# Overlapping the tail of the graph/attention tile phase with the start of the expert phase, with index constants built on the vector engine and some scalar and vector work reordered

A Trainium2 kernel in raw Bass, reviewed for correctness before it was run.

## The reference

~~~python
import numpy as np
import jax
import jax.numpy as jnp
def _softmax(x, axis=-1):
    return jax.nn.softmax(x, axis=axis)
def _gelu(x):
    return jax.nn.gelu(x, approximate=True)
def _silu(x):
    return jax.nn.silu(x)
def _sigmoid(x):
    return jax.nn.sigmoid(x)
def _layernorm(x, axis=-1, eps=1e-05):
    m = jnp.mean(x, axis=axis, keepdims=True)
    v = jnp.var(x, axis=axis, keepdims=True)
    return (x - m) / jnp.sqrt(v + eps)
def _scatter_add(tgt, idx, src, axis=0):
    return tgt.at[idx].add(src)
def _segment_sum(src, seg, n):
    return jax.ops.segment_sum(src, seg, n)
kernel_name = 'mk_gps_d1_gnn_r8_d6d706'
def setup_inputs(seed: int=0):
    np.random.seed(seed)
    _w = jnp.asarray
    def _rec_inputs():
        import jax
        import jax.numpy as jnp
        _gk = jax.random.key(seed)
        x = -0.0002117 + 1 * jax.random.normal(jax.random.fold_in(_gk, 1), (1250, 512), jnp.float32)
        _s = jax.random.randint(jax.random.fold_in(_gk, 2), (10000,), 0, 1250, jnp.int32)
        _d = jax.random.randint(jax.random.fold_in(_gk, 3), (10000,), 0, 1250, jnp.int32)
        _loop = jnp.arange(1250, dtype=jnp.int32)
        src = jnp.concatenate([_s, _d, _loop])
        dst = jnp.concatenate([_d, _s, _loop])
        _o = jnp.argsort(dst, stable=True)
        src = src[_o]
        dst = dst[_o]
        return (x, src, dst)
    x, src, dst = _rec_inputs()
    def _L0_gnn_setup():
        import jax, jax.numpy as jnp
        import numpy as np
        N_NODES = 6250
        N_EDGES = 187500
        D = 512
        LN_EPS = 1e-05
        def _layer_norm(x, gamma, beta):
            mu = jnp.mean(x, axis=-1, keepdims=True)
            var = jnp.mean(jnp.square(x - mu), axis=-1, keepdims=True)
            return (x - mu) * jax.lax.rsqrt(var + LN_EPS) * gamma + beta
        key = jax.random.key(seed)
        ks = jax.random.split(key, 8)
        scale = 1.0 / np.sqrt(D)
        return {'node_feature': jax.random.normal(ks[0], (N_NODES, D), dtype=jnp.float32), 'edge_index': jax.random.randint(ks[1], (2, N_EDGES), 0, N_NODES, dtype=jnp.int32), 'W_l': jax.random.uniform(ks[2], (D, D), jnp.float32, -scale, scale), 'b_l': jnp.zeros((D,), jnp.float32), 'W_r': jax.random.uniform(ks[3], (D, D), jnp.float32, -scale, scale), 'gamma': jnp.ones((D,), jnp.float32), 'beta': jnp.zeros((D,), jnp.float32)}
    _L0_gnn_all = _L0_gnn_setup()
    _L0_gnn_in = {k: v for k, v in _L0_gnn_all.items() if k in ('W_l', 'b_l', 'W_r', 'gamma', 'beta')}
    del _L0_gnn_all
    def _L0_mix_setup():
        import jax, jax.numpy as jnp
        import numpy as np
        NUM_HEADS = 16
        EPS = 1e-15
        key = jax.random.key(seed)
        k1, k2, k3, k4 = jax.random.split(key, 4)
        B, N, C = (4, 2048, 512)
        x = jax.random.normal(k1, (B, N, C), dtype=jnp.float32)
        qkv_weight = jax.random.normal(k2, (3 * C, C), dtype=jnp.float32) * 0.02
        proj_weight = jax.random.normal(k3, (C, C), dtype=jnp.float32) * 0.02
        proj_bias = jax.random.normal(k4, (C,), dtype=jnp.float32) * 0.02
        return {'x': x, 'qkv_weight': qkv_weight, 'proj_weight': proj_weight, 'proj_bias': proj_bias}
    _L0_mix_all = _L0_mix_setup()
    _L0_mix_in = {k: v for k, v in _L0_mix_all.items() if k in ('qkv_weight', 'proj_weight', 'proj_bias')}
    del _L0_mix_all
    def _L0_ffn_setup():
        import jax, jax.numpy as jnp
        import numpy as np
        B, S, D, O = (1, 256, 512, 512)
        H, QD, K, PK = (8, 256, 16, 256)
        N = PK * PK
        HALF = QD // 2
        def _l2norm(x):
            n = jnp.sqrt(jnp.sum(x * x, axis=-1, keepdims=True))
            return x / jnp.maximum(n, 1e-12)
        key = jax.random.key(seed)
        ks = jax.random.split(key, 9)
        return {'hidden_states': jax.random.normal(ks[0], (B, S, D), jnp.float32), 'Wq': jax.random.normal(ks[1], (H * QD, D), jnp.float32) * 0.02, 'bq': jnp.zeros((H * QD,), jnp.float32), 'ln_g': jnp.ones((QD,), jnp.float32), 'ln_b': jnp.zeros((QD,), jnp.float32), 'keys0': jax.random.normal(ks[2], (PK, HALF), jnp.float32) * 0.02, 'keys1': jax.random.normal(ks[3], (PK, HALF), jnp.float32) * 0.02, 'expert_down': jax.random.normal(ks[4], (N, D), jnp.float32) * 0.02, 'expert_up': jax.random.normal(ks[5], (N, O), jnp.float32) * 0.02}
    _L0_ffn_all = _L0_ffn_setup()
    _L0_ffn_in = {k: v for k, v in _L0_ffn_all.items() if k in ('Wq', 'bq', 'ln_g', 'ln_b', 'keys0', 'keys1', 'expert_down', 'expert_up')}
    del _L0_ffn_all
    return {'x': x, 'src': src, 'dst': dst, 'L0_gnn_W_l': _L0_gnn_in['W_l'], 'L0_gnn_b_l': _L0_gnn_in['b_l'], 'L0_gnn_W_r': _L0_gnn_in['W_r'], 'L0_gnn_gamma': _L0_gnn_in['gamma'], 'L0_gnn_beta': _L0_gnn_in['beta'], 'L0_mix_qkv_weight': _L0_mix_in['qkv_weight'], 'L0_mix_proj_weight': _L0_mix_in['proj_weight'], 'L0_mix_proj_bias': _L0_mix_in['proj_bias'], 'L0_ffn_Wq': _L0_ffn_in['Wq'], 'L0_ffn_bq': _L0_ffn_in['bq'], 'L0_ffn_ln_g': _L0_ffn_in['ln_g'], 'L0_ffn_ln_b': _L0_ffn_in['ln_b'], 'L0_ffn_keys0': _L0_ffn_in['keys0'], 'L0_ffn_keys1': _L0_ffn_in['keys1'], 'L0_ffn_expert_down': _L0_ffn_in['expert_down'], 'L0_ffn_expert_up': _L0_ffn_in['expert_up']}
def reference(x, src, dst, L0_gnn_W_l, L0_gnn_b_l, L0_gnn_W_r, L0_gnn_gamma, L0_gnn_beta, L0_mix_qkv_weight, L0_mix_proj_weight, L0_mix_proj_bias, L0_ffn_Wq, L0_ffn_bq, L0_ffn_ln_g, L0_ffn_ln_b, L0_ffn_keys0, L0_ffn_keys1, L0_ffn_expert_down, L0_ffn_expert_up):
    import jax
    import jax.numpy as jnp
    def _L0_gnn_ref(node_feature, edge_index, W_l, b_l, W_r, gamma, beta):
        import jax, jax.numpy as jnp
        import numpy as np
        N_NODES = 6250
        N_EDGES = 187500
        D = 512
        LN_EPS = 1e-05
        def _layer_norm(x, gamma, beta):
            mu = jnp.mean(x, axis=-1, keepdims=True)
            var = jnp.mean(jnp.square(x - mu), axis=-1, keepdims=True)
            return (x - mu) * jax.lax.rsqrt(var + LN_EPS) * gamma + beta
        n = node_feature.shape[0]
        residual = node_feature
        h = _layer_norm(node_feature, gamma, beta)
        src, dst = (edge_index[0], edge_index[1])
        summed = jax.ops.segment_sum(h[src], dst, num_segments=n)
        cnt = jax.ops.segment_sum(jnp.ones((src.shape[0],), h.dtype), dst, num_segments=n)
        mean = summed / jnp.maximum(cnt, 1.0)[:, None]
        out = mean @ W_l.T + b_l + h @ W_r.T
        out = jax.nn.relu(out)
        return out + residual
    def _L0_mix_ref(x, qkv_weight, proj_weight, proj_bias):
        import jax, jax.numpy as jnp
        import numpy as np
        NUM_HEADS = 16
        EPS = 1e-15
        B, N, C = x.shape
        H = NUM_HEADS
        D = C // H
        qkv = (x @ qkv_weight.T).reshape(B, N, 3, C)
        q = jax.nn.relu(qkv[:, :, 0]).reshape(B, N, H, D)
        k = jax.nn.relu(qkv[:, :, 1]).reshape(B, N, H, D)
        v = qkv[:, :, 2].reshape(B, N, H, D)
        qf = q.astype(jnp.float32)
        kf = k.astype(jnp.float32)
        vf = v.astype(jnp.float32)
        v_pad = jnp.concatenate([vf, jnp.ones_like(vf[..., :1])], axis=-1)
        vk = jnp.einsum('bnhc,bnhd->bhcd', v_pad, kf)
        vk_q = jnp.einsum('bnhd,bhcd->bnhc', qf, vk)
        proj_input = (vk_q[..., :-1] / (vk_q[..., -1:] + EPS)).astype(x.dtype).reshape(B, N, C)
        return proj_input @ proj_weight.T + proj_bias
    def _L0_ffn_ref(hidden_states, Wq, bq, ln_g, ln_b, keys0, keys1, expert_down, expert_up):
        import jax, jax.numpy as jnp
        import numpy as np
        B, S, D, O = (1, 256, 512, 512)
        H, QD, K, PK = (8, 256, 16, 256)
        N = PK * PK
        HALF = QD // 2
        def _l2norm(x):
            n = jnp.sqrt(jnp.sum(x * x, axis=-1, keepdims=True))
            return x / jnp.maximum(n, 1e-12)
        b, s, d = hidden_states.shape
        q = (hidden_states @ Wq.T + bq).reshape(b, s, H, QD)
        mu = jnp.mean(q, axis=-1, keepdims=True)
        var = jnp.mean((q - mu) ** 2, axis=-1, keepdims=True)
        q = (q - mu) / jnp.sqrt(var + 1e-05) * ln_g + ln_b
        q0, q1 = (q[..., :HALF], q[..., HALF:])
        s0 = jnp.einsum('bshq,eq->bshe', _l2norm(q0), _l2norm(keys0))
        s1 = jnp.einsum('bshq,eq->bshe', _l2norm(q1), _l2norm(keys1))
        sc0, ix0 = jax.lax.top_k(s0, K)
        sc1, ix1 = jax.lax.top_k(s1, K)
        cs = (sc0[..., :, None] + sc1[..., None, :]).reshape(b, s, H, K * K)
        ci = (ix0[..., :, None] + ix1[..., None, :]).reshape(b, s, H, K * K)
        fs, pos = jax.lax.top_k(cs, K)
        fi = jnp.take_along_axis(ci, pos, axis=-1)
        w = jax.nn.softmax(fs, axis=-1)
        down = expert_down[fi]
        up = expert_up[fi]
        inner = jnp.einsum('bsd,bshkd->bshk', hidden_states, down)
        act = jax.nn.gelu(inner, approximate=False)
        out = jnp.einsum('bshk,bshko->bso', act * w, up)
        return out
    edge_index = jnp.stack([src, dst])
    xn = _layernorm(x, axis=-1)
    x = x + _L0_gnn_ref(xn, edge_index, L0_gnn_W_l, L0_gnn_b_l, L0_gnn_W_r, L0_gnn_gamma, L0_gnn_beta) + _L0_mix_ref(xn[None], L0_mix_qkv_weight, L0_mix_proj_weight, L0_mix_proj_bias)[0]
    x = x + _L0_ffn_ref(_layernorm(x, axis=-1)[None], L0_ffn_Wq, L0_ffn_bq, L0_ffn_ln_g, L0_ffn_ln_b, L0_ffn_keys0, L0_ffn_keys1, L0_ffn_expert_down, L0_ffn_expert_up)[0]
    return x
_drawn_inputs = setup_inputs
def setup_inputs(seed=0):
    import zlib
    import numpy as np
    out = dict(_drawn_inputs(seed))
    spreads = {'L0_gnn_b_l': (0.0, 0.1),
     'L0_gnn_gamma': (1.0, 0.2),
     'L0_gnn_beta': (0.0, 0.278),
     'L0_ffn_bq': (0.0, 0.8),
     'L0_ffn_ln_g': (1.0, 0.6),
     'L0_ffn_ln_b': (0.0, 0.8)}
    factors = {'L0_mix_qkv_weight': 8.0,
     'L0_mix_proj_weight': 8.0,
     'L0_mix_proj_bias': 6.161,
     'L0_ffn_Wq': 8.0,
     'L0_ffn_keys0': 8.0,
     'L0_ffn_keys1': 8.0,
     'L0_ffn_expert_down': 8.0,
     'L0_ffn_expert_up': 8.0}
    for name, (base, spread) in spreads.items():
        noise = np.random.default_rng([zlib.crc32(name.encode()), seed]).standard_normal(out[name].shape)
        drawn = base * np.exp(spread * noise) if base else spread * noise
        out[name] = jnp.asarray(drawn.astype(out[name].dtype))
    for name, factor in factors.items():
        out[name] = (out[name] * factor).astype(out[name].dtype)
    return out
~~~

## The kernel before

This version passed the check below.

Parts that the change does not touch are left out, as marked.

~~~python
from contextlib import ExitStack
import concourse.bass as bass
from concourse import mybir
def build(nc, x, src, dst, W_l, b_l, W_r, gamma, beta, qkv_w, proj_w, proj_b,
          Wq, bq, ln_g, ln_b, keys0, keys1, e_down, e_up, out):
    dt = mybir.dt
    F32, F16, BF16, I32, U32 = dt.float32, dt.float16, dt.bfloat16, dt.int32, dt.uint32
    ALU = mybir.AluOpType
    ACT = mybir.ActivationFunctionType
    AX = mybir.AxisListType
    ds = bass.ds
    N, D = x.shape
    T = 125
    NT = N // T
    KC = D // 128
    E = src.shape[0]
    NC = E // T
    CH = NC // 2
    AB = 418
    AW = 3 * AB
    EPS = 1e-5
    EPS_DEN = 1e-15
    H, QD = 8, 256
    TK = 16
    NK = keys0.shape[0]
    ROWS = [TK // (i + 1) for i in range(TK)]
    OFF = [sum(ROWS[:i]) for i in range(TK)]
    C = sum(ROWS)
    PAIRS = ((0, 1), (1, 2), (2, 3), (3, 4), (4, 5), (5, 8), (8, 16))
    RING = 4
    LO, HI = 64, 8
    TP = 126
    WSCALE = 1024.0
    LOWEST = -3.0e38
    LEAST_NORM = 1e-12
    ctx = ExitStack()
    with ctx:
        def sb(name, shape, dtype=F32):
            return ctx.enter_context(nc.sbuf_tensor(name, shape, dtype))
        def sem(name):
            return ctx.enter_context(nc.semaphore(name))
        ps = ctx.enter_context(nc.psum_tensor("ps", [128, 8, 512], F32))
# ... lines 43 to 49 left out
        P = arena[0:T, 0:5120].rearrange("p (t d) -> p t d", d=D)
        R = arena[0:T, 5120:10240].rearrange("p (t d) -> p t d", d=D)
# ... lines 52 to 74 left out
        wlim = win[:, 1204:1244].rearrange("p (s m) -> p s m", s=4)
        ov = arena[0:1, 0:1700].rearrange("p (m c) -> p m c", c=NC)
        ov2 = arena[0:1, 1700:3400].rearrange("p (m c) -> p m c", c=NC)
        ring_end = 15240 + RING * AW
        S1 = arena[0:T, 15240:ring_end].bitcast(F16).rearrange("p (s u n) -> p s u n", s=RING, u=2)
        D1 = arena[0:T, ring_end:ring_end + RING * 128].bitcast(F16).rearrange("p (s u n) -> p s u n", s=RING, u=2)
        meanS = arena[0:T, 21280:21792]
        projS = arena[0:T, 21792:22304]
        qh = arena[0:T, 0:2048]
        sc = arena[0:T, 2048:6144].rearrange("p (h f e) -> p h f e", h=H, f=2)
        sc2 = arena[0:T, 6144:6656].rearrange("p (f e) -> p f e", f=2)
        eq = arena[0:T, 6656:9856].bitcast(F16).rearrange("p (h c r) -> p h c r", h=H, r=TK)
        cirep = arena[0:T, 9856:13056].bitcast(F16).rearrange("p (h c r) -> p h c r", h=H, r=TK)
        Lh = arena[:, 13056:17088].bitcast(F16).rearrange("p (q t) -> p q t", t=TP)
        iotaL = arena[:, 17088:21120].bitcast(F16).rearrange("p (q t) -> p q t", t=TP)
        Hh = arena[:, 21120:22632].bitcast(F16).rearrange("p (s q t) -> p s q t", s=3, t=TP)
        iotaH = iotaL[:, 0:HI, :]
        gelu2 = arena[:, 22632:24440].rearrange("p (s w) -> p s w", s=2)[:, :, 0:4 * T]
        iotaC = arena[0:T, 23136:23536].bitcast(F16).rearrange("p (c r) -> p c r", r=TK)
        ident = sb("ident", [128, 128])
        ones = sb("ones", [128, 1])
        zero16 = sb("zero16", [1, 512], F16)
        iotaN = sb("iotaN", [T, AW], F16)
        ecol = sb("ecol", [T, 3 * NC])
        ends = sb("ends", [CH, 4])
        bounds = sb("bounds", [1, 3, NT], I32)
        side = sb("side", [128, 3760])
        As = side[0:T, AW:2 * AW]
        AT = side[0:T, 2 * AW:2 * AW + NT * T].rearrange("p (s t) -> p s t", s=NT)
        y = side[0:T, 0:512]
        vT = side[:, 512:1012].rearrange("p (f h t) -> p f h t", f=2, h=2)
        v2 = side[:, 1012:1512].rearrange("p (f h t) -> p f h t", f=2, h=2)
        top = side[0:T, 1512:1768].rearrange("p (f h r) -> p f h r", f=2, h=H)
        topi = side[0:T, 1768:2024].bitcast(U32).rearrange("p (f h r) -> p f h r", f=2, h=H)
        topif = side[0:T, 2024:2280].rearrange("p (f h r) -> p f h r", f=2, h=H)
        cs = side[0:T, 2280:2680].rearrange("p (h c) -> p h c", h=H)
        ci = side[0:T, 2680:3080].rearrange("p (h c) -> p h c", h=H)
        lo_i = side[:, 3180:3430].bitcast(I32).rearrange("p (s t) -> p s t", s=2)
        lo16, hi16, wh16, wl16 = (side[:, 3430 + 63 * n:3493 + 63 * n].bitcast(F16) for n in range(4))
        posf = side[0:T, 3682:3746].bitcast(F16).rearrange("p (h r) -> p h r", h=H)
        cs2 = side[0:T, 3080:3180].rearrange("p (s c) -> p s c", s=2)
        xnT = sb("xnT", [128, 2, KC, T])
        hT = sb("hT", [128, 1, KC, T])
        ksum = sb("ksum", [128, 4])
        den = xnT[:, 0, :, :]
# ... lines 120 to 122 left out
        bmean = sb("bmean", [H, 1])
        wmean = sb("wmean", [128, KC, H])
        x1mean = sb("x1mean", [T, NT])
        x1rstd = sb("x1rstd", [T, NT])
        cols = sb("cols", [128, 12])
# ... lines 128 to 137 left out
        GT = hT[:, 0, :, :]
# ... lines 139 to 177 left out
        GROUPS = [(rows(qkv_w, g), qkvT[:, :, 512 * g:512 * (g + 1)]) for g in range(3)]
        GROUPS += [(rows(W_l, 0), WlT), (rows(W_r, 0), WrT), (rows(proj_w, 0), projT)]
        EARLY = len(GROUPS)
        GROUPS += [(rows(Wq, g), WqT[:, :, 512 * g:512 * (g + 1)]) for g in range(4)]
        GROUPS += [(rows(e_down, 0), downT)]
        PREP_BANK = [3, 4]
        FROM_ONE = [
# ... lines 185 to 204 left out
        def _(sp):
# ... lines 206 to 209 left out
            for g in range(2):
                sp.dma_start(stage[:, g, :, :], GROUPS[g][0]).then_inc(stage_loaded[g], 16)
            sp.dma_start(xs[:, :, :], x.rearrange("(t p) d -> p t d", p=T)).then_inc(x_loaded, 16)
            for g in range(2, EARLY):
                sp.wait_ge(prep_tr, 4 * (g - 1))
# ... lines 215 to 227 left out
        def _(pool):
            steps = [0]
            def step(ins):
                steps[0] += 1
                ins.then_inc(pool_step, 1)
                pool.wait_ge(pool_step, steps[0])
            def iota(ap, pattern, base=0):
                step(nc.gpsimd.iota(ap, pattern=pattern, base=base, channel_multiplier=0,
                                    allow_small_or_imprecise_dtypes=True))
            step(nc.gpsimd.memset(ident[:, :], 0.0))
            step(nc.gpsimd.affine_select(out=ident[:, :], in_=ident[:, :], compare_op=ALU.not_equal, fill=1.0, base=0,
                                         pattern=[[-1, 128]], channel_multiplier=1))
            step(nc.gpsimd.memset(bmask, 0.0))
            for b in range(4):
                step(nc.gpsimd.memset(bmask[32 * b:32 * b + 32, 32 * b:32 * b + 32], 1.0))
            for ap, value in ((ones[:, :], 1.0), (minus_half[:, :], -0.5), (zero16[:, :], 0.0), (onesb[:, :], 1.0)):
                step(nc.gpsimd.memset(ap, value))
            iota(iotaN[:, :], [[1, AW]])
            iota(tile_lo, [[T, NT]])
            iota(chunk_up, [[1, NC]], 1)
            iota(chunk_down, [[-1, NC]], NC)
            pool.sem_inc(consts_ready, 1)
            def rsqrt(ap, ready):
                nc.gpsimd.tensor_tensor(ap, ap, minus_half[0:ap.shape[0], 0:ap.shape[1]], ALU.pow).then_inc(ready, 1)
            pool.wait_ge(kss_ready, 1)
            rsqrt(kss[:, :], krs_ready)
            pool.wait_ge(small_loaded, 16 * 6)
            with pool.Fori(0, NT) as i:
                for u in range(2):
                    pool.wait_ge(var1_ready, i * 2 + (u + 1))
                    rsqrt(rs[:, u:u + 1], rstd1_ready)
                pool.wait_ge(xn_ready, i + 1)
                pool.sem_inc(sums_open, 1)
                nc.gpsimd.tensor_tensor(xs[:, ds(i, 1), :], xs[:, ds(i, 1), :], xn.unsqueeze(1), ALU.add)\
                    .then_inc(pad_ready, 1)
                pool.wait_ge(pad_ready, i + 1)
                pool.sem_inc(sums_open, 1)
                nc.gpsimd.tensor_tensor(xs[:, ds(i, 1), :], xs[:, ds(i, 1), :], pb_bc.unsqueeze(1), ALU.add)\
                    .then_inc(xs_ready, 1)
            pool.wait_ge(yvar_ready, NT)
            nc.gpsimd.tensor_tensor(x1rstd[:, :], x1rstd[:, :], minus_half[0:T, 0:NT], ALU.pow).then_inc(yrstd_ready, 1)
            def stats(n, j):
                a = slice(2 * j, 2 * j + 2)
                pool.wait_ge(ssq_ready, n * 8 + (2 * j + 2))
                pool.sem_inc(sums_open, 1)
                nc.gpsimd.tensor_scalar(rs[:, a], ssq[:, a], EPS, None, ALU.add).then_inc(qvar_ready, 1)
                pool.wait_ge(qvar_ready, n * 4 + (j + 1))
                rsqrt(rs[:, a], qstat_ready)
            def squares(n, j):
                pool.wait_ge(vT_ready, n * 4 + (j + 2))
                pool.wait_ge(nrm_ps, n * 4 + (j + 1))
                nc.gpsimd.tensor_tensor(v2, vT, vT, ALU.mult).then_inc(v2_ready, 1)
            def inverse_norms(n):
                pool.wait_ge(nvar_ready, n + 1)
                rsqrt(nrm[:, :], nrstd_ready)
            def index_sums(i):
                pool.wait_ge(topif_ready, i + 1)
                a, b = topif[:, 0, :, :], topif[:, 1, :, :]
                for i0, i1 in PAIRS:
                    n, m = ROWS[i0], i1 - i0
                    o = ci[:, :, OFF[i0]:OFF[i0] + m * n].rearrange("p h (i j) -> p h i j", j=n)
                    last = nc.gpsimd.tensor_tensor(
                        o, a[:, :, i0:i1].unsqueeze(3).to_broadcast([T, H, m, n]),
                        b[:, :, 0:n].unsqueeze(2).to_broadcast([T, H, m, n]), ALU.add)
                last.then_inc(ci_ready, 1)
            def prologue():
                stats(0, 0)
                stats(0, 1)
                squares(0, 0)
                stats(0, 2)
                squares(0, 1)
                stats(0, 3)
                squares(0, 2)
                squares(0, 3)
                inverse_norms(0)
                pool.wait_ge(x1_ready, NT + 1)
                iota(iotaC, [[1, C], [0, TK]])
                iota(iotaL, [[1, LO], [0, TP]])
                for a in (lo16, hi16, wh16, wl16):
                    step(nc.gpsimd.memset(a, 0.0))
                pool.sem_inc(iotas_ready, 1)
            def iteration(i, p, n, n2):
                if n is not None:
                    stats(n, 0)
                    stats(n, 1)
                    squares(n, 0)
                    stats(n, 2)
                    squares(n, 1)
                    stats(n, 3)
                index_sums(i)
                if n is not None:
                    squares(n, 2)
                    squares(n, 3)
                    inverse_norms(n)
            iterations(pool, prologue, iteration)
        @block.scalar
        def _(act):
# ... lines 325 to 363 left out
            def mean_and_projection(p):
                act.wait_ge(agg_ready, p + 2)
                act.wait_ge(x1_ready, p + 1)
                nc.scalar.activation(meanS, ps[0:T, 7, :], ACT.Identity, scale=cnt[:, 1:2]).then_inc(mean_out, 1)
                act.wait_ge(proj_ready, p + 2)
# ... lines 369 to 391 left out
            def queries_in(n):
                act.wait_ge(yT_ps, n + 1)
                nc.scalar.activation(yT, ps[:, 2, 0:4 * T].rearrange("p (k t) -> p k t", k=KC), ACT.Copy)\
                    .then_inc(yT_ready, 1)
# ... lines 396 to 406 left out
            def affine(n, j):
# ... lines 408 to 414 left out
                last.then_inc(vT_ready, 1)
            def scores_out(n, j, cur):
                for h in (2 * j, 2 * j + 1):
                    if cur is not None:
                        act.wait_ge(topk_done, cur * 8 + (h + 1))
                    act.wait_ge(s_ps, n * 8 + (h + 2))
                    nc.scalar.activation(sc[:, h, :, :],
                                         ps[0:T, 3 + h % 2, :].rearrange("p (f e) -> p f e", f=2), ACT.Copy)\
                        .then_inc(sc_ready, 1)
            def activate(n, p):
# ... lines 425 to 428 left out
                nc.scalar.activation(gelu2[:, ds(n % 2, 1), :], ps[:, 7:8, 0:4 * T], ACT.Gelu)\
                    .then_inc(gelu_ready, 1)
            def spread_sums(i, half):
                if half == 0:
                    act.wait_ge(ci_ready, i + 1)
                a = slice(4 * half, 4 * half + 4)
                nc.scalar.activation(cirep[:, a, :, :], ci[:, a, :].unsqueeze(3).to_broadcast([T, 4, C, TK]), ACT.Copy)\
                    .then_inc(cirep_ready, 1)
            def expert_weights_out(p):
# ... lines 438 to 443 left out
            def scores(n, cur, p):
                affine(n, 0)
                scores_out(n, 0, cur)
                square(n, 2)
                affine(n, 1)
                normalize(n, 2)
                scores_out(n, 1, cur)
                square(n, 3)
                affine(n, 2)
                normalize(n, 3)
                activate(n, p)
                scores_out(n, 2, cur)
                affine(n, 3)
                if cur is not None:
                    spread_sums(cur, 0)
                scores_out(n, 3, cur)
                if cur is not None:
                    spread_sums(cur, 1)
            def prologue():
                queries_in(0)
                square(0, 0)
                square(0, 1)
                normalize(0, 0)
                normalize(0, 1)
                scores(0, None, None)
                queries_in(1)
                square(1, 0)
                square(1, 1)
            def iteration(i, p, n, n2):
                if n is not None:
                    normalize(n, 0)
                    normalize(n, 1)
                if p is not None:
                    expert_weights_out(p)
                if n is not None:
                    scores(n, i, p)
                else:
                    spread_sums(i, 0)
                    spread_sums(i, 1)
                if n2 is not None:
                    queries_in(n2)
                act.wait_ge(exp_in, i + 1)
                nc.scalar.activation(fs[:, :, :], fs[:, :, :], ACT.Exp).then_inc(exp_out, 1)
                if n2 is not None:
                    square(n2, 0)
                act.wait_ge(wT_ps, i + 1)
                nc.scalar.activation(wh16[:, 0:T], ps[:, 7, 0:T], ACT.Copy, scale=WSCALE).then_inc(wh_ready, 1)
                if n2 is not None:
                    square(n2, 1)
            iterations(act, prologue, iteration)
            expert_weights_out(NT - 1)
        @block.vector
        def _(dve):
            def prep(g):
                for o in (0, 2):
                    dve.wait_ge(prep_tr, 4 * g + o + 1)
                    nc.vector.tensor_copy(GROUPS[g][1][:, :, 128 * o:128 * o + 128],
                                          ps[:, PREP_BANK[0], :].rearrange("p (k q) -> p k q", k=KC))\
                        .then_inc(prep_dve, 1)
            steps = [0]
            def step(ins):
                steps[0] += 1
                ins.then_inc(dve_step, 1)
                dve.wait_ge(dve_step, steps[0])
            def clear_steps(n):
                dve.wait_ge(dve_step, n)
                dve.sem_clear(dve_step)
# ... lines 511 to 515 left out
            nc.vector.tensor_copy(ecol[:, 0:2 * NC], ps[0:T, 7, 0:2 * NC])\
                .then_inc(ecol_ready, 1)
            nc.vector.memset(ecol[:, 2 * NC:2 * NC + 1], -1.0).then_inc(pads_ready, 1)
            dve.wait_ge(ends_tr, 1)
            step(nc.vector.tensor_copy(ends_row, ps[0:1, 6, 0:2 * NC].rearrange("p (s c) -> p s c", s=2)))
# ... lines 521 to 548 left out
            nc.vector.tensor_tensor(keysN[:, :, :], keys_raw[:, :, :], kss[:, :].unsqueeze(2).to_broadcast([128, 4, 128]),
                                    ALU.mult).then_inc(keys_normed, 1)
            dve.wait_ge(keys_tr, 1)
            nc.vector.tensor_copy(knT[:, :, :], ps[:, 7, :].rearrange("p (f e) -> p f e", f=2)).then_inc(knT_ready, 1)
# ... lines 553 to 564 left out
            with dve.Fori(0, NT // 2) as i2:
                for u in range(2):
# ... lines 567 to 577 left out
                    nc.vector.tensor_scalar(xn, xs[:, ds(i, 1), :].rearrange("p a d -> p (a d)"), mv[:, 0, 0:1],
                                            rs[:, 0:1], ALU.subtract, ALU.mult).then_inc(xn_ready, 1)
                    dve.wait_ge(xn_ready, i + 1)
                    nc.vector.bn_stats(bn[:, 1, :], xn).then_inc(dve_step, 1)
# ... lines 582 to 594 left out
                    dve.wait_ge(mm_ready, i * 5 + 2)
                    nc.vector.tensor_tensor(R[:, ds(i, 1), :], ps[0:T, 3:4, :], bl_bc.unsqueeze(1), ALU.add)\
                        .then_inc(r_out, 1)
                    dve.wait_ge(mm_ready, i * 5 + 4)
                    dve.wait_ge(kv_done, i + 1)
                    nc.vector.tensor_copy(vS, ps[0:T, 2, :]).then_inc(v_out, 1)
                    clear_steps(4)
            dve.wait_ge(kv_closed, 1)
            nc.vector.tensor_tensor(Mb[:, :, :], ps[:, 5, :].rearrange("p (g c) -> p g c", g=4),
                                    bmask[:, :].unsqueeze(1).to_broadcast([128, 4, 128]), ALU.mult)
            nc.vector.tensor_copy(ksum[:, :], ps[:, 6, 0:4]).then_inc(attn_ready, 1)
            dve.wait_ge(attn_ready, 1)
            nc.vector.tensor_tensor(Kb[:, :, :], ksum[:, :].unsqueeze(2).to_broadcast([128, 4, 128]),
                                    bmask[:, :].unsqueeze(1).to_broadcast([128, 4, 128]), ALU.mult)\
                .then_inc(attn_ready, 1)
            for g in range(EARLY, len(GROUPS)):
                prep(g)
            dve.wait_ge(xs_ready, NT + 1)
            dve.wait_ge(p_out, NT)
            dve.wait_ge(pads_ready, 1)
            def onehots(m):
                first = dve.value_load(bounds[0:1, 0, ds(m, 1)], min_val=0, max_val=NC)
                pairs = dve.value_load(bounds[0:1, 1, ds(m, 1)], min_val=0, max_val=CH)
                before = dve.value_load(bounds[0:1, 2, ds(m, 1)], min_val=0, max_val=CH * NT)
                with dve.Fori(0, pairs) as n:
                    k = before + n
                    slot = k % RING
                    dve.wait_ge(onehots_free, k + 1)
                    for u in range(2):
                        nc.vector.tensor_scalar(S1[:, ds(slot, 1), u, :].rearrange("p a n -> p (a n)"), iotaN[:, :],
                                                ecol[:, ds(first + n * 2 + u, 1)], None, ALU.is_equal)
                        last = nc.vector.tensor_scalar(D1[:, ds(slot, 1), u, 0:T].rearrange("p a n -> p (a n)"),
                                                       iotaN[:, ds(m * T, T)], ecol[:, ds(first + n * 2 + (u + NC), 1)],
                                                       None, ALU.is_equal)
                    last.then_inc(onehots_ready, 1)
            def attend(p):
                dve.wait_ge(A_out, p + 2)
                dve.wait_ge(mean_out, p + 1)
                nc.vector.tensor_scalar(cnt[:, 1:2], cnt[:, 0:1], 1.0, None, ALU.max).then_inc(dve_step, 1)
                dve.wait_ge(dve_step, 1)
                nc.vector.reciprocal(cnt[:, 1:2], cnt[:, 1:2]).then_inc(degree_ready, 1)
                dve.wait_ge(den_out, p + 1)
                nc.vector.reciprocal(den, den).then_inc(dve_step, 1)
                dve.wait_ge(dve_step, 2)
                nc.vector.tensor_tensor(pin, ps[:, 5, 0:4 * T].rearrange("p (g t) -> p g t", g=4), den, ALU.mult)\
                    .then_inc(pin_ready, 1)
            def sum_up(q, k=2):
                dve.wait_ge(mean_out, q + 2)
                nc.vector.tensor_tensor(gnn[:, :].unsqueeze(1), meanS.unsqueeze(1), R[:, ds(q, 1), :], ALU.add)\
                    .then_inc(dve_step, 1)
                dve.wait_ge(dve_step, k + 1)
                nc.vector.scalar_tensor_tensor(out=gnn[:, :].unsqueeze(1), in0=gnn[:, :].unsqueeze(1), scalar=0.0,
                                               in1=xs[:, ds(q, 1), :], op0=ALU.max, op1=ALU.add).then_inc(dve_step, 1)
                dve.wait_ge(dve_step, k + 2)
                dve.wait_ge(proj_out, q + 2)
                nc.vector.tensor_tensor(xs[:, ds(q, 1), :], gnn[:, :].unsqueeze(1), projS.unsqueeze(1), ALU.add)\
                    .then_inc(x1_ready, 1)
                dve.wait_ge(x1_ready, q + 2)
                dve.sem_inc(scores_seen, 1)
                nc.vector.bn_stats(bn[:, 0, :], xs[:, ds(q, 1), :].rearrange("p a d -> p (a d)")).then_inc(dve_step, 1)
                dve.wait_ge(dve_step, k + 3)
                nc.vector.bn_aggr(mv[:, 0, :], bn[:, 0, :]).then_inc(dve_step, 1)
                dve.wait_ge(dve_step, k + 4)
                nc.vector.tensor_scalar(x1rstd[:, ds(q, 1)], mv[:, 0, 1:2], EPS, None, ALU.add)
                nc.vector.tensor_copy(x1mean[:, ds(q, 1)], mv[:, 0, 0:1]).then_inc(yvar_ready, 1)
            def iteration2(m, p, q):
                onehots(m)
                if p is not None:
                    attend(p)
                if q is not None:
                    sum_up(q)
                if p is not None and q is None:
                    dve.wait_ge(prep_act, 2 * len(GROUPS))
                    dve.wait_ge(prep_dve, 2 * len(GROUPS))
                    nc.vector.tensor_reduce(wmean[:, :, :], WqT.rearrange("p k (h e) -> p k h e", h=H), AX.X, ALU.add)\
                        .then_inc(dve_step, 1)
                    dve.wait_ge(dve_step, 3)
                    nc.vector.tensor_scalar(wmean[:, :, :], wmean[:, :, :], 1.0 / QD, None, ALU.mult)\
                        .then_inc(dve_step, 1)
                    clear_steps(4)
                elif p is not None:
                    clear_steps(6)
            def center_weights():
                w = WqT.rearrange("p k (h e) -> p k h e", h=H)
                for k in range(KC):
                    last = nc.vector.tensor_tensor(w[:, k, :, :], w[:, k, :, :],
                                                   wmean[:, k, :].unsqueeze(2).to_broadcast([128, H, QD]), ALU.subtract)
                last.then_inc(Wq_centered, 1)
            def last_tiles():
                attend(NT - 1)
                sum_up(NT - 2)
                clear_steps(6)
                center_weights()
                sum_up(NT - 1, 0)
                clear_steps(4)
            tiles(dve, iteration2, last_tiles)
            count = [0]
            def done(ins):
                count[0] += 1
                ins.then_inc(dve_step, 1)
                return count[0]
            def need(k):
                dve.wait_ge(dve_step, k)
            def norm_x1(n):
                if isinstance(n, int) and n == 0:
                    dve.wait_ge(yrstd_ready, 1)
                else:
                    dve.wait_ge(yT_ps, n)
                nc.vector.tensor_scalar(y, xs[:, ds(n, 1), :].rearrange("p a d -> p (a d)"), x1mean[:, ds(n, 1)],
                                        x1rstd[:, ds(n, 1)], ALU.subtract, ALU.mult).then_inc(y_ready, 1)
            def two_rounds(pairs):
                k = [done(nc.vector.max(v[:, 0:8], x)) for x, x2, v, p in pairs]
                k2 = []
                for (x, x2, v, p), kk in zip(pairs, k):
                    need(kk)
                    k2.append(done(nc.vector.match_replace(x2, v[:, 0:8], x, LOWEST)))
                    nc.vector.max_index(p[:, 0:8], v[:, 0:8], x)
                k = []
                for (x, x2, v, p), kk in zip(pairs, k2):
                    need(kk)
                    k.append(done(nc.vector.max(v[:, 8:16], x2)))
                for (x, x2, v, p), kk in zip(pairs, k):
                    need(kk)
                    last = nc.vector.max_index(p[:, 8:16], v[:, 8:16], x2)
                return last
            def sort_scores(i, h):
                dve.wait_ge(sc_ready, i * H + (h + 2))
                dve.sem_inc(scores_seen, 1)
                two_rounds([(sc[:, h, f, :], sc2[:, f, :], top[:, f, h, :], topi[:, f, h, :]) for f in range(2)])\
                    .then_inc(topk_done, 1)
            def norms_out(n):
                dve.wait_ge(nrm_ps, n * 4 + 5)
                need(done(nc.vector.tensor_copy(nrm[:, :], norms)))
                nc.vector.tensor_scalar(nrm[:, :], nrm[:, :], LEAST_NORM ** 2, None, ALU.max).then_inc(nvar_ready, 1)
            def pair_and_weigh(i, n, n2):
# ... lines 730 to 752 left out
                nc.vector.tensor_tensor(fs, fs, esum[:, :].unsqueeze(2).to_broadcast([T, H, TK]),
                                        ALU.subtract).then_inc(exp_in, 1)
                k = done(nc.vector.tensor_tensor(eq, posf.unsqueeze(2).to_broadcast([T, H, C, TK]),
                                                 iotaC.unsqueeze(1).to_broadcast([T, H, C, TK]), ALU.is_equal))
# ... lines 757 to 774 left out
                nc.vector.tensor_tensor(fs, fs, esum[:, :].unsqueeze(2).to_broadcast([T, H, TK]),
                                        ALU.mult).then_inc(w_ready, 1)
                if n is not None:
                    norms_out(n)
# ... lines 779 to 791 left out
                need(k_h)
                k = done(nc.vector.tensor_tensor(Hh[:, 2, :, :], hi16.unsqueeze(1).to_broadcast([128, HI, TP]),
                                                 iotaH, ALU.is_equal))
                need(k)
                for s, w in ((0, wh16), (1, wl16)):
                    last = nc.vector.tensor_tensor(Hh[:, s, :, :], Hh[:, 2, :, :],
                                                   w.unsqueeze(1).to_broadcast([128, HI, TP]), ALU.mult)
                last.then_inc(onehot3, 1)
            def apply_weights(p):
                dve.wait_ge(W0_ready, p * 2 + 2)
                for b2 in range(2):
                    c = min(64, T - 64 * b2)
                    k = done(nc.vector.scalar_tensor_tensor(
                        out=W0[:, 64 * b2:64 * b2 + c, :],
                        in0=ps[:, 5 + b2, 0:8 * c].rearrange("p (t j) -> p t j", j=8)[:, :, 4:8],
                        scalar=1.0 / WSCALE, in1=W0[:, 64 * b2:64 * b2 + c, :], op0=ALU.mult, op1=ALU.add))
                need(k)
                dve.wait_ge(gelu_ready, p + 1)
                nc.vector.tensor_tensor(GT, W0.rearrange("p t j -> p j t"),
                                        gelu2[:, ds(p % 2, 1), :].rearrange("p a (j t) -> p (a j) t", t=T),
                                        ALU.mult).then_inc(G_ready, 1)
            def finish(p):
                dve.wait_ge(out_ps, p + 1)
                dve.wait_ge(stored, p * 16 + 1)
                nc.vector.tensor_tensor(res[:, :].unsqueeze(1), xs[:, ds(p, 1), :], ps[0:T, 7:8, :], ALU.add)\
                    .then_inc(res_ready, 1)
            def prologue():
                norm_x1(0)
                sort_scores(0, 0)
                norm_x1(1)
                for h in range(1, H):
                    sort_scores(0, h)
                norms_out(0)
                clear_steps(count[0])
                count[0] = 0
            def iteration(i, p, n, n2):
                for h in range(H):
                    if p is not None:
                        sort_scores(i, h)
                    if p is not None and h == 3:
                        apply_weights(p)
                    if p is not None and h == 5:
                        finish(p)
                if p is None:
                    dve.wait_ge(iotas_ready, 1)
                pair_and_weigh(i, n, n2)
                clear_steps(count[0])
                count[0] = 0
            iterations(dve, prologue, iteration)
            apply_weights(NT - 1)
            finish(NT - 1)
        @block.tensor
        def _(pe):
            def prep(g):
                pe.wait_ge(stage_loaded[g % 2], 16 * (g // 2 + 1))
                for o in range(4):
                    if 2 * g + o // 2 >= 1:
                        pe.wait_ge(prep_act if o % 2 else prep_dve, 2 * g + o // 2)
                    for k in range(KC):
                        last = nc.tensor.transpose(ps[:, PREP_BANK[o % 2], 128 * k:128 * k + 128],
                                                   stage[:, g % 2, o, 128 * k:128 * k + 128], ident[:, :])
# ... lines 853 to 855 left out
            for s in range(2):
                for h in range(2):
                    last = nc.tensor.transpose(ps[0:T, 7, NC * s + CH * h:NC * s + CH * h + CH], edge_f[:, s, h, :],
                                               ident[0:CH, 0:CH])
            last.then_inc(edge_tr, 1)
# ... lines 861 to 920 left out
            nc.tensor.matmul(ps[:, 5, :], zero16[:, 0:128], zero16[:, :], start=False, stop=True)
            nc.tensor.matmul(ps[:, 6, 0:4], zero16[:, 0:128], zero16[:, 0:4], start=False, stop=True).then_inc(kv_closed, 1)
            pe.wait_ge(q_out, NT + 1)
            pe.wait_ge(k_out, NT + 1)
# ... lines 925 to 974 left out
            def attention(m):
                pe.wait_ge(proj_out, m + 1)
                for g in range(4):
                    q_ap = qT[:, g, ds(m * T, T)]
                    nc.tensor.matmul(ps[:, 5, T * g:T * g + T], Mb[:, g, :], q_ap, start=True, stop=True)
                    last = nc.tensor.matmul(ps[:, 6, T * g:T * g + T], Kb[:, g, :], q_ap, start=True, stop=True)
                last.then_inc(nd_ready, 1)
            def iteration2(m, p, q):
                counts(m)
                if p is not None:
                    aggregate(p)
                    project(p)
                transpose_counts(m, 0)
                transpose_counts(m, 1)
                attention(m)
                transpose_counts(m, 2)
            def last_tile():
                aggregate(NT - 1)
                project(NT - 1)
            tiles(pe, iteration2, last_tile)
            pe.wait_ge(x1_ready, NT + 1)
            pe.wait_ge(knT_ready, 1)
            pe.wait_ge(bq_ready, 48)
            pe.wait_ge(Wq_centered, 1)
            pe.wait_ge(up_loaded, 16)
            def queries(n, j):
                pe.wait_ge(qh_ready, n * 8 + max(2 * j - 2, 0) + 1)
                for k in range(KC):
                    nc.tensor.matmul(ps[0:T, j % 2, :], yT[:, k, :], WqT[:, k, 512 * j:512 * j + 512],
                                     start=(k == 0), stop=False)
                nc.tensor.matmul(ps[0:T, j % 2, :], onesb[:, :], bq3[:, 512 * j:512 * j + 512], start=False,
                                 stop=True).then_inc(q_ps, 1)
            def head(n):
                pe.wait_ge(y_ready, n + 1)
                pe.wait_ge(vT_ready, n * 4 + 1)
                for k in range(KC):
                    last = nc.tensor.transpose(ps[:, 2, T * k:T * k + T], y[:, 128 * k:128 * k + 128],
                                               ident[0:T, 0:T])
                last.then_inc(yT_ps, 1)
                pe.wait_ge(yT_ready, n + 1)
                queries(n, 0)
# ... lines 1016 to 1033 left out
            def query_norms(n, j):
# ... lines 1035 to 1040 left out
                last.then_inc(nrm_ps, 1)
            def inner(n, cur, p):
                if p is not None:
                    pe.wait_ge(res_ready, n)
# ... lines 1045 to 1050 left out
                last.then_inc(inner_ps, 1)
            def body(n, cur, p):
                transpose_queries(n, 0)
                queries(n, 2)
# ... lines 1055 to 1115 left out
_INS = ["x", "src", "dst", "L0_gnn_W_l", "L0_gnn_b_l", "L0_gnn_W_r", "L0_gnn_gamma", "L0_gnn_beta",
        "L0_mix_qkv_weight", "L0_mix_proj_weight", "L0_mix_proj_bias", "L0_ffn_Wq", "L0_ffn_bq", "L0_ffn_ln_g",
        "L0_ffn_ln_b", "L0_ffn_keys0", "L0_ffn_keys1", "L0_ffn_expert_down", "L0_ffn_expert_up"]
def kernel(**inputs):
# ... lines 1120 to 1125 left out
    for name in _INS:
        a = _np.ascontiguousarray(inputs[name])
        arrays[f"in_{name}"] = a
        args.append(nc.dram_tensor(f"in_{name}", a.shape, _mybir.dt.from_np(a.dtype), kind="ExternalInput").ap())
    args.append(nc.dram_tensor("out", inputs["x"].shape, _mybir.dt.float32, kind="ExternalOutput").ap())
# ... lines 1131 to 1134 left out
~~~

## The change

The change shortens the seam between the graph/attention tiles and the expert layer. The last tile's work is reordered so that weight centering fills waits, and tile 0's normalised row is produced before the last tile is summed, so the tensor engine need not wait for all of x1. The reciprocal deviations are computed in two parts to allow this. The constant tables move from GpSimd to vector copies of a 128-partition `iotaN`. Half of the index-sum spreading and the `finish` step move later in the steady loop.

~~~diff
--- before.py
+++ after.py
@@ -93,9 +93,9 @@
         iotaC = arena[0:T, 23136:23536].bitcast(F16).rearrange("p (c r) -> p c r", r=TK)
         ident = sb("ident", [128, 128])
         ones = sb("ones", [128, 1])
         zero16 = sb("zero16", [1, 512], F16)
-        iotaN = sb("iotaN", [T, AW], F16)
+        iotaN = sb("iotaN", [128, AW], F16)
         ecol = sb("ecol", [T, 3 * NC])
         ends = sb("ends", [CH, 4])
         bounds = sb("bounds", [1, 3, NT], I32)
         side = sb("side", [128, 3760])
@@ -263,10 +263,12 @@
                 pool.wait_ge(pad_ready, i + 1)
                 pool.sem_inc(sums_open, 1)
                 nc.gpsimd.tensor_tensor(xs[:, ds(i, 1), :], xs[:, ds(i, 1), :], pb_bc.unsqueeze(1), ALU.add)\
                     .then_inc(xs_ready, 1)
-            pool.wait_ge(yvar_ready, NT)
-            nc.gpsimd.tensor_tensor(x1rstd[:, :], x1rstd[:, :], minus_half[0:T, 0:NT], ALU.pow).then_inc(yrstd_ready, 1)
+            for a, b in ((0, NT - 1), (NT - 1, NT)):
+                pool.wait_ge(yvar_ready, b)
+                nc.gpsimd.tensor_tensor(x1rstd[:, a:b], x1rstd[:, a:b], minus_half[0:T, a:b], ALU.pow)\
+                    .then_inc(yrstd_ready, 1)
             def stats(n, j):
                 a = slice(2 * j, 2 * j + 2)
                 pool.wait_ge(ssq_ready, n * 8 + (2 * j + 2))
                 pool.sem_inc(sums_open, 1)
@@ -299,14 +301,8 @@
                 stats(0, 3)
                 squares(0, 2)
                 squares(0, 3)
                 inverse_norms(0)
-                pool.wait_ge(x1_ready, NT + 1)
-                iota(iotaC, [[1, C], [0, TK]])
-                iota(iotaL, [[1, LO], [0, TP]])
-                for a in (lo16, hi16, wh16, wl16):
-                    step(nc.gpsimd.memset(a, 0.0))
-                pool.sem_inc(iotas_ready, 1)
             def iteration(i, p, n, n2):
                 if n is not None:
                     stats(n, 0)
                     stats(n, 1)
@@ -456,10 +452,8 @@
                 affine(n, 3)
                 if cur is not None:
                     spread_sums(cur, 0)
                 scores_out(n, 3, cur)
-                if cur is not None:
-                    spread_sums(cur, 1)
             def prologue():
                 queries_in(0)
                 square(0, 0)
                 square(0, 1)
@@ -478,11 +472,13 @@
                 if n is not None:
                     scores(n, i, p)
                 else:
                     spread_sums(i, 0)
-                    spread_sums(i, 1)
                 if n2 is not None:
                     queries_in(n2)
+                spread_sums(i, 1)
+                if p is None:
+                    act.wait_ge(iotas_ready, 1)
                 act.wait_ge(exp_in, i + 1)
                 nc.scalar.activation(fs[:, :, :], fs[:, :, :], ACT.Exp).then_inc(exp_out, 1)
                 if n2 is not None:
                     square(n2, 0)
@@ -620,12 +616,12 @@
                     k = before + n
                     slot = k % RING
                     dve.wait_ge(onehots_free, k + 1)
                     for u in range(2):
-                        nc.vector.tensor_scalar(S1[:, ds(slot, 1), u, :].rearrange("p a n -> p (a n)"), iotaN[:, :],
+                        nc.vector.tensor_scalar(S1[:, ds(slot, 1), u, :].rearrange("p a n -> p (a n)"), iotaN[0:T, :],
                                                 ecol[:, ds(first + n * 2 + u, 1)], None, ALU.is_equal)
                         last = nc.vector.tensor_scalar(D1[:, ds(slot, 1), u, 0:T].rearrange("p a n -> p (a n)"),
-                                                       iotaN[:, ds(m * T, T)], ecol[:, ds(first + n * 2 + (u + NC), 1)],
+                                                       iotaN[0:T, ds(m * T, T)], ecol[:, ds(first + n * 2 + (u + NC), 1)],
                                                        None, ALU.is_equal)
                     last.then_inc(onehots_ready, 1)
             def attend(p):
                 dve.wait_ge(A_out, p + 2)
@@ -673,19 +669,28 @@
                         .then_inc(dve_step, 1)
                     clear_steps(4)
                 elif p is not None:
                     clear_steps(6)
-            def center_weights():
+            def center_weights(ks):
                 w = WqT.rearrange("p k (h e) -> p k h e", h=H)
-                for k in range(KC):
+                for k in ks:
                     last = nc.vector.tensor_tensor(w[:, k, :, :], w[:, k, :, :],
                                                    wmean[:, k, :].unsqueeze(2).to_broadcast([128, H, QD]), ALU.subtract)
                 last.then_inc(Wq_centered, 1)
+            def norm_x1(n, first=False):
+                if not first:
+                    dve.wait_ge(yT_ps, n)
+                nc.vector.tensor_scalar(y, xs[:, ds(n, 1), :].rearrange("p a d -> p (a d)"), x1mean[:, ds(n, 1)],
+                                        x1rstd[:, ds(n, 1)], ALU.subtract, ALU.mult).then_inc(y_ready, 1)
             def last_tiles():
+                sum_up(NT - 2, 0)
+                clear_steps(4)
+                center_weights((0, 1))
                 attend(NT - 1)
-                sum_up(NT - 2)
-                clear_steps(6)
-                center_weights()
+                clear_steps(2)
+                center_weights((2, 3))
+                dve.wait_ge(yrstd_ready, 1)
+                norm_x1(0, True)
                 sum_up(NT - 1, 0)
                 clear_steps(4)
             tiles(dve, iteration2, last_tiles)
             count = [0]
@@ -694,15 +699,8 @@
                 ins.then_inc(dve_step, 1)
                 return count[0]
             def need(k):
                 dve.wait_ge(dve_step, k)
-            def norm_x1(n):
-                if isinstance(n, int) and n == 0:
-                    dve.wait_ge(yrstd_ready, 1)
-                else:
-                    dve.wait_ge(yT_ps, n)
-                nc.vector.tensor_scalar(y, xs[:, ds(n, 1), :].rearrange("p a d -> p (a d)"), x1mean[:, ds(n, 1)],
-                                        x1rstd[:, ds(n, 1)], ALU.subtract, ALU.mult).then_inc(y_ready, 1)
             def two_rounds(pairs):
                 k = [done(nc.vector.max(v[:, 0:8], x)) for x, x2, v, p in pairs]
                 k2 = []
                 for (x, x2, v, p), kk in zip(pairs, k):
@@ -815,9 +813,15 @@
                 dve.wait_ge(stored, p * 16 + 1)
                 nc.vector.tensor_tensor(res[:, :].unsqueeze(1), xs[:, ds(p, 1), :], ps[0:T, 7:8, :], ALU.add)\
                     .then_inc(res_ready, 1)
             def prologue():
-                norm_x1(0)
+                done(nc.vector.tensor_copy(iotaL, iotaN[:, 0:LO].unsqueeze(2).to_broadcast([128, LO, TP])))
+                done(nc.vector.tensor_copy(iotaC, iotaN[0:T, 0:C].unsqueeze(2).to_broadcast([T, C, TK])))
+                dve.wait_ge(yrstd_ready, 2)
+                for a in (lo16, hi16, wh16, wl16):
+                    last = nc.vector.memset(a, 0.0)
+                last.then_inc(iotas_ready, 1)
+                dve.wait_ge(iotas_ready, 1)
                 sort_scores(0, 0)
                 norm_x1(1)
                 for h in range(1, H):
                     sort_scores(0, h)
@@ -829,12 +833,10 @@
                     if p is not None:
                         sort_scores(i, h)
                     if p is not None and h == 3:
                         apply_weights(p)
-                    if p is not None and h == 5:
+                    if p is not None and h == 6:
                         finish(p)
-                if p is None:
-                    dve.wait_ge(iotas_ready, 1)
                 pair_and_weigh(i, n, n2)
                 clear_steps(count[0])
                 count[0] = 0
             iterations(dve, prologue, iteration)
@@ -991,9 +993,8 @@
             def last_tile():
                 aggregate(NT - 1)
                 project(NT - 1)
             tiles(pe, iteration2, last_tile)
-            pe.wait_ge(x1_ready, NT + 1)
             pe.wait_ge(knT_ready, 1)
             pe.wait_ge(bq_ready, 48)
             pe.wait_ge(Wq_centered, 1)
             pe.wait_ge(up_loaded, 16)
~~~

## The check

The check is the build for the chip, then a run in the instruction-level simulator with its race detector on. The run must end, and the outputs must be finite and agree with the reference within bounds. The ways it can end:

A. it passes
B. a data race: two accesses to the same memory (SBUF, PSUM or DRAM) that nothing orders, a PSUM bank conflict among them
C. a semaphore race: a wait that different increments can meet, or an increment or clear that is not ordered with a wait and can change what the wait sees
D. deadlock or hang: instructions wait on each other for ever, whether the build finds the cycle, the simulator stops, or the run times out
E. NaN or inf turns up in an output or on the way
F. wrong values: finite, but they differ from the reference by more than the check allows
G. a read of memory that was never written or still holds another tile's data, or an access out of bounds
H. the build refuses the kernel: no space, an operand or instruction that the hardware rules do not allow, or a check of the builder such as low-precision accumulation
I. the chip stops the program with an error

## The review, before the run

**PE without `pe.wait_ge(x1_ready, NT + 1)`.**
- `head(0)` still waits for `y_ready` 1, then transposes into bank 2. `queries(0, 0)` waits for `yT_ready`.
- ACT signals `yT_ready` in `queries_in(0)`, after `mean_and_projection(NT-1)` in its program order. So banks 7 and 5/6 are evacuated before PE reuses them.
- `attention(m)` waits for `proj_out`, which suggests that the projection uses bank 5 or 6, not bank 2.
- The overlap with `sum_up(9)` is short. The second GpSimd pow waits for `yvar_ready` 10 and precedes `stats(0,0)`, so everything after `normalize(0,0)` follows tile 9's sum.
- Inside that window only y, yT, the square outputs and banks 0–2 are written. `y` is `side[0:T, 0:512]`, while As starts at 1254 and AT at 2508. meanS and projS (21280–22304) are not touched.
- `gnn` and `yT` are declared in omitted lines, so an alias there cannot be excluded.

**`Wq_centered` rises twice, but PE waits for 1.** The first half alone satisfies that wait. However, `norm_x1(0, True)` follows `center_weights((2, 3))` on the in-order vector queue. PE waits for its `y_ready` before any query matmul reads WqT, so the second half is ordered too.

**Last tiles with NT = 10.**
- `sum_up(8, 0)` needs `mean_out` 10 and `proj_out` 10. Neither depends on `attend(9)`, which itself waits for `mean_out` 10.
- ACT's tile 9 mean needs `x1_ready` 10, which now arrives earlier.
- `dve_step` runs 4, clear, 2, clear, 4, clear. These match `clear_steps(4)`, `(2)` and `(4)`, starting from the zero left by the loop's `clear_steps(6)`.

**x1rstd.**
- The first pow covers columns 0–8 after `yvar_ready` 9. DVE waits for `yrstd_ready` 1 before reading column 0, and before `sum_up(9)` writes column 9.
- `yrstd_ready` 2 is awaited in the prologue before `norm_x1(1)`. x1mean is covered through the same chain. There is no cycle: the first pow needs only `sum_up(8)`.

**Constants.**
- iotaL is 64×126 fp16, which is 4032 words, and iotaC is 50×16, which is 400 words. Both views match their copies, and 0..63 is exact in fp16.
- iotaL overwrites S1/D1. `attend(9)` waited for `A_out` 11, so PE's counts are done.
- lo16 to wl16 overlay AT. `sum_up(9)` waited for `mean_out` 11, so the aggregation has read AT.
- iotaC lies in the gap between the two gelu2 slots (23132–23536).
- The last memset raises `iotas_ready` once. DVE waits for it, and ACT waits before writing wh16.
- The two `done` copies count from a cleared `dve_step`, so later `need` values stay aligned.

**iotaN at 128 partitions.** It costs the same bytes per partition. The visible uses became `iotaN[0:T, ...]`.

**`finish` at h == 6.** It still precedes `pair_and_weigh`. Sorting head 6 uses scores from the previous iteration, so PE's wait for `res_ready` in `inner` closes no loop.

**`spread_sums(i, 1)` after `queries_in(n2)`.**
- There are still two increments of `cirep_ready` per iteration, and the prologue has none.
- A deadlock needs the vector engine to wait for the second half of cirep before `norm_x1(n2)`, or PE to transpose the indices before `head(n2)`.
- The old order already required yT before ACT's exp, which suggests an early `norm_x1(n2)`. The omitted lines of `pair_and_weigh` and the PE loop hold the proof.

The place that deserves the least trust is this `spread_sums` move, followed by the hidden aliases of yT and gnn. Numerics are unchanged: the same operations run on the same values.

A 77%, B 7%, C 2%, D 8%, E 1%, F 2%, G 1%, H 2%, I 0%.

Forecast: A.

## The result

The version failed with a data race.

~~~text
RaceCondition: Single-core race (core 0)
READ(cnt) without proper synchronization with prior op WRITE(cnt) which is DVE instruction #654, but this READ is only synchronized with DVE instructions through #646.
Prior Instruction I-1708 : DVE Reciprocal wait:S[dve_step]>=1 out=[dt.float32@cnt_set+1:[[2, 125], [1, 1]]] in=[dt.float32@cnt_set+1:[[2, 125], [1, 1]]]  update:S[degree_ready]++1
Current Instruction I-609 : ACT Activation wait:S[x1_ready]>=10 out=[dt.float32@arena_set+21280:[[25480, 125], [1, 512]]] in=[dt.float32@ps_set+3584:[[4096, 125], [1, 512]], 0, dt.float32@cnt_set+1:[[2, 125], [1, 1]], 0] func=ActivationFunctionType.Identity  update:S[mean_out]++1
~~~

## The repair

A later version passed the same check. Against the failing version:

~~~diff
--- before.py
+++ after.py
@@ -353,18 +353,19 @@
                     nc.scalar.activation(kS, ps[0:T, 4, :], ACT.Relu).then_inc(k_out, 1)
                     act.wait_ge(mm_ready, i * 5 + 5)
                     nc.scalar.activation(qT[:, :, ds(i * T, T)],
                                          ps[:, 3, 0:4 * T].rearrange("p (g t) -> p g t", g=4), ACT.Relu)\
                         .then_inc(q_out, 1)
             for g in range(EARLY, len(GROUPS)):
                 prep(g)
             def mean_and_projection(p):
                 act.wait_ge(agg_ready, p + 2)
+                act.wait_ge(degree_ready, p + 2)
                 act.wait_ge(x1_ready, p + 1)
                 nc.scalar.activation(meanS, ps[0:T, 7, :], ACT.Identity, scale=cnt[:, 1:2]).then_inc(mean_out, 1)
                 act.wait_ge(proj_ready, p + 2)
                 nc.scalar.activation(projS, ps[0:T, 5, :], ACT.Copy).then_inc(proj_out, 1)
             def counts_out(m, b):
                 act.wait_ge(AT_ps, m * 3 + (b + 2))
                 n = min(4, NT - 4 * b)
                 nc.scalar.activation(AT[:, 4 * b:4 * b + n, :],
                                      ps[0:T, 3 + b % 2, 0:n * T].rearrange("p (s t) -> p s t", s=n), ACT.Copy)\
~~~

## Why

**The fault.** ACT reads the inverse degree in `mean_and_projection(p)`:

`nc.scalar.activation(meanS, ps[0:T, 7, :], ACT.Identity, scale=cnt[:, 1:2])`

Of the lines shown, the only waits before it are `act.wait_ge(agg_ready, p + 2)` and `act.wait_ge(x1_ready, p + 1)`. DVE writes `cnt[:, 1:2]` in `attend(p)`, whose reciprocal raises `degree_ready`. `mean_and_projection` itself does not wait on that semaphore.

**Why it passed before.** `sum_up(q)` raises `x1_ready` to q + 2, so p + 1 is reached by `sum_up(p - 1)`. The old order in `last_tiles` was `attend(NT - 1)`, then `sum_up(NT - 2)`. `iteration2` likewise calls `attend(p)` before `sum_up(q)`. Because the DVE queue is in order, and the check counts a semaphore raised by one DVE instruction as covering the earlier ones ("through #646"), `x1_ready` at p + 1 also meant that the reciprocal of tile p was done. The wait's direct duty is another one: meanS and projS of tile p - 1 must have been read before ACT overwrites them. It covered cnt only through the order of two calls.

**What the change did.** The new `last_tiles` runs `sum_up(NT - 2, 0)`, `center_weights((0, 1))`, then `attend(NT - 1)`. With NT = 10, `sum_up(8)` raises `x1_ready` to 10 before `attend(9)` has touched cnt. ACT's read for p = 9 waits for exactly 10, as the message prints: `wait:S[x1_ready]>=10`. Once `agg_ready` also reaches 11, that read may run while DVE is still in the weight centering.

**The tool's numbers fit.** After the `tensor_tensor` that raises `x1_ready` come:
- `bn_stats`, `bn_aggr`, the EPS `tensor_scalar` and the x1mean `tensor_copy`, which make 4;
- the two subtractions of `center_weights((0, 1))`, which make 6;
- the `max` with 1.0, which makes 7;
- the reciprocal, which makes 8.

Counting only compute instructions, 646 + 8 = 654. The read is synchronised "through #646", the x1 add, and the prior write is #654, the reciprocal. The input at `ps_set+3584` is bank 7 (7 × 512), and the output at `arena_set+21280` is meanS.

**The repair.** It is one line: `act.wait_ge(degree_ready, p + 2)`. This waits on the semaphore that the reciprocal itself raises, so the read is ordered wherever `attend` stands. It is a cure, and it keeps the new overlap. The p + 2 implies one starting increment of `degree_ready`, made in lines not printed. With no such increment, p = 9 would wait for 11 when only 10 `attend` calls raise it.

No new cycle arises. `attend(9)` raises `degree_ready` before it waits for `den_out`. Its own waits before that need `A_out` 11 and `mean_out` 10, and the latter comes from tile 8.

The repair has no unrelated lines. The version with it passed, so the split pow, the vector-built iotas, the dropped PE wait, the moved `spread_sums` and the later `finish` are not what failed here.

**Not settled.** For p = 0 the wait is `x1_ready` 1, which no `sum_up` supplies. What ordered tile 0's read before the change lies in omitted lines. The trace shows neither the value ACT actually read nor how late the aggregation of tile 9 usually ends.

## On a chip

The fault would be real on a chip: nothing shown makes ACT wait for the reciprocal, so the last tile's mean could be scaled by tile 8's inverse degree or by the clamped degree before inversion, giving finite wrong rows. This rests on the code, the tool's message and the Trainium skill page "Trainium Architecture — The Big Picture", which says engines run independently and that unsynchronised access to the same memory is a real hazard. Whether timing would hit the window on a given run is not shown.

## The review in hindsight

The review held the decisive fact and did not use it: "ACT's tile 9 mean needs `x1_ready` 10, which now arrives earlier." It treated an earlier arrival as good news, a matter of liveness and semaphore counts. It did not ask what else the later arrival had been protecting.

The line before made the same move: "Neither depends on `attend(9)`, which itself waits for `mean_out` 10." That shows the swapped order can run, not that every reader of `attend(9)`'s results still waits for it.

The code needed was printed. `mean_and_projection` reads `scale=cnt[:, 1:2]` after waits on `agg_ready` and `x1_ready` only. `attend` writes `cnt[:, 1:2]` and raises `degree_ready`. Listing what `attend` writes (cnt, den, pin) and asking, for each reader, which semaphore covers it would have left cnt resting on `x1_ready` alone among the visible lines. Counting DVE instructions from the x1 add to the reciprocal would then have shown the gap.

cnt never appears in the review. Its doubt went to the moved `spread_sums` and to possible aliases, and the repaired version passed with both unchanged. B was given 7%.

## What to carry to other kernels

When two blocks on one engine are swapped, list every buffer that the block now running later writes, and for each reader on another engine find the semaphore waits that order it after the write. If the one it rests on is raised by the block that now runs first, and no other wait covers the write, the old order was carrying the dependency, and without it the reader needs a wait that covers the write. A semaphore that now rises earlier is a question about safety, not only about progress. Where the producer already raises a semaphore of its own, as `degree_ready` here, wait on that one.
